# A change to a kernel

A Trainium2 kernel in raw Bass. Each change is traced through the code before it is run; then its result is given, and at the end why.

## The inputs

From the reference program:

~~~python
kernel_name = 'mk_conv_preact_d4_conv_nhwc256_0eda12'
~~~

The reference program's inputs, by name, type and shape:

~~~text
x: float32 [8, 32, 32, 256]
L0_conv_Wq: float32 [256, 256]
L0_conv_Wk: float32 [256, 256]
L0_conv_Wv: float32 [256, 256]
L0_conv_Wo: float32 [256, 256]
L0_conv_ln_g: float32 [32]
L0_conv_ln_b: float32 [32]
L1_conv_W_up: float32 [1024, 256]
L1_conv_conv_w: float32 [512, 1, 4]
L1_conv_conv_b: float32 [512]
L1_conv_Wq: float32 [128, 4, 4]
L1_conv_Wk: float32 [128, 4, 4]
L1_conv_Wv: float32 [128, 4, 4]
L1_conv_W_i: float32 [8, 1536]
L1_conv_b_i: float32 [8]
L1_conv_W_f: float32 [8, 1536]
L1_conv_b_f: float32 [8]
L1_conv_norm_w: float32 [512]
L1_conv_skip: float32 [512]
L1_conv_W_down: float32 [256, 512]
L2_conv_qkv_w: float32 [768, 256]
L2_conv_qkv_b: float32 [768]
L2_conv_proj_w: float32 [256, 256]
L2_conv_proj_b: float32 [256]
L2_conv_rpb: float32 [8, 13, 13]
L3_conv_w_qkv: float32 [768, 256]
L3_conv_w_qn: float32 [32]
L3_conv_w_kn: float32 [32]
L3_conv_w_wp: float32 [16, 256]
L3_conv_b_wp: float32 [16]
L3_conv_w_on: float32 [256]
L3_conv_w_out: float32 [256, 256]
~~~

## The kernel

This version passes the check below. Parts that the changes do not touch are left out, as marked.

~~~python
import concourse.bass as bass
from concourse import mybir
from contextlib import ExitStack
import numpy as np
F32 = mybir.dt.float32
BF16 = mybir.dt.bfloat16
ALU = mybir.AluOpType
ACT = mybir.ActivationFunctionType
AX = mybir.AxisListType
B, SIDE, C = 8, 32, 256
T = SIDE * SIDE
P = 128
NT = T // P
HALVES = C // P
ROWS = P // SIDE
NH = 8
HD = C // NH
BANK = 512
# ... lines 19 to 21 left out
TAPS = 4
WIN = 7
NEG = -1.0e30
MASKW = (2 * (NT - 1) * ROWS + ROWS) * SIDE
class Layer:
    def __init__(self, nc, ctx, tag):
        self.nc, self.ctx, self.tag, self.sems = nc, ctx, tag, []
        self.ps = ctx.enter_context(nc.psum_tensor(tag + "_psum", [P, 8 * BANK], F32))
    def sb(self, name, shape, dt=F32):
        return self.ctx.enter_context(self.nc.sbuf_tensor(self.tag + "_" + name, shape, dt))
# ... lines 32 to 50 left out
def shape_constants():
# ... lines 52 to 54 left out
    part = np.arange(P)
    pr, pc = part // SIDE, part % SIDE
    half = 1.0 / 10000.0 ** np.linspace(0.0, 1.0, HD // 2)
# ... lines 58 to 119 left out
def groupnorm(nc, L, g, x_in, xn, bank, b, load=None):
# ... lines 121 to 191 left out
class Split:
    Q = ((0, 1, 2), (0, 0, 1))
    K = ((0, 0, 0), (1, 2, 1))
    ROWS = 3 * HD
    SLOTS = 4
    def __init__(self, L, parts=None):
# ... lines 198 to 213 left out
    def vector(self, nc, dve, qk, halves=range(HALVES)):
        for g in halves:
            for part in range(2):
                for side in range(2):
                    u = side * HALVES + g
                    dve.wait_ge(self.part_ready, 6 * g + 2 * part + side + 1)
                    if part > 0:
                        dve.wait_ge(self.rest_ready, 4 * g + 2 * (part - 1) + side + 1)
# ... lines 222 to 237 left out
def project(nc, out, w, act, m, n0, n1):
    tiles = w.shape[1]
    for k in range(tiles):
        i = nc.tensor.matmul(out, w[:, k, m * P:(m + 1) * P], act[:, k, n0:n1], start=(k == 0), stop=(k == tiles - 1))
    return i
# ... lines 243 to 247 left out
class Ring:
    def __init__(self, L, order, count, first, width):
        self.at = {name: n for n, name in enumerate(order)}
        self.ps, self.count, self.first, self.width = L.ps, count, first, width
# ... lines 252 to 256 left out
    def region(self, name):
        c0 = self.first + self.where(name)[0] * self.width
        return self.ps[:, c0:c0 + self.width]
# ... lines 260 to 263 left out
    def is_full(self, eng, name):
        s, turn = self.where(name)
        eng.wait_ge(self.full[s], turn + 1)
# ... lines 267 to 269 left out
    def filled(self, name):
        return self.full[self.where(name)[0]]
# ... lines 272 to 275 left out
        def sb(name, shape, dt=F32):
            return nc.sbuf_tensor("shared_" + name, shape, dt).__enter__()
# ... lines 278 to 292 left out
class Groups:
# ... lines 294 to 314 left out
    def combine(self, nc, dve, step):
# ... lines 316 to 321 left out
        nc.vector.tensor_tensor(self.mv[:, :, 1], self.mv[:, :, 1], self.sqm[:, :], ALU.add).then_inc(self.got_moments, 1)
    def average(self, nc, pe, ring, b):
        pe.wait_ge(self.got_moments, b + 1 - self.done)
        ring.may_fill(pe, ("gn", b))
        nc.tensor.matmul(ring.region(("gn", b))[:, 0:2 * HALVES], self.group_mean[:, :],
                         self.mv[:, :, :].rearrange("p h k -> p (h k)"), start=True,
                         stop=True).then_inc(ring.filled(("gn", b)), 1)
    def collect(self, nc, dve, ring, b):
# ... lines 330 to 332 left out
        nc.vector.tensor_scalar(self.negm[:, :], src[:, :, 0], -1.0, 0.0, ALU.mult,
                                ALU.add).then_inc(ring.took(("gn", b)), 1)
    def variance(self, nc, pool, step, ring, b):
# ... lines 336 to 338 left out
        nc.gpsimd.tensor_scalar(self.var[:, :], self.var[:, :], 0.0, 1e-5, ALU.max, ALU.add).then_inc(self.got_var, 1)
# ... lines 340 to 349 left out
TILE = 4
KEYS = TILE + WIN - 1
NKEY = KEYS * KEYS
BANDS = SIDE // TILE
STEP = 4
STEPS = T // TILE ** 2 // STEP
# ... lines 356 to 383 left out
    for H in range(HALF_BATCHES):
# ... lines 385 to 387 left out
def layer0(nc, A, x, y, added, shared):
    with ExitStack() as ctx:
        L = Layer(nc, ctx, "l0")
        PS = L.ps
        ring = Ring(L, layer0_order(), 3, 0, T)
        vstep, pstep = Chain(L.sem("vstep")), Chain(L.sem("pstep"))
# ... lines 394 to 396 left out
        wo = L.sb("wo", [P, HALVES, C])
# ... lines 398 to 420 left out
        sized, weighed, summed = L.sem("sized"), L.sem("weighed"), L.sem("summed")
        o_copied, d_copied, den_ready = L.sem("o_copied"), L.sem("d_copied"), L.sem("den_ready")
# ... lines 423 to 443 left out
        def pair_added(eng, p):
            eng.wait_ge(added[p % 3], 16 * (p // 3 + 1))
# ... lines 446 to 450 left out
        with nc.Block() as block:
# ... lines 452 to 486 left out
            def _(pe):
                def fill(name):
# ... lines 489 to 523 left out
                    i.then_inc(ring.filled(name), 1)
                def scores(H, n):
# ... lines 526 to 528 left out
                    for p in range(2):
# ... lines 530 to 536 left out
                        i.then_inc(ring.filled(name), 1)
                def weigh(N):
# ... lines 539 to 542 left out
                    if J == 0 and N > 0:
                        pe.wait_ge(o_copied, N // NT)
# ... lines 545 to 550 left out
                    i.then_inc(weighed, 1)
# ... lines 552 to 589 left out
            def _(dve):
# ... lines 591 to 607 left out
                def finish_first_key():
# ... lines 609 to 613 left out
                    nc.vector.tensor_tensor(qk[:, 0, 1, :], qk[:, 0, 1, :], sw[:, 1, :], ALU.add).then_inc(rot_done, 1)
# ... lines 615 to 639 left out
                def weight(H, n):
                    N, g, m, J = quad(H, n)
                    s0 = (NT - 1 - J) * ROWS * SIDE + m * BANK
                    if N >= 2:
                        dve.wait_ge(weighed, N - 1)
# ... lines 645 to 686 left out
            def _(act):
                LN_SET = "natural_log_exp_and_others"
                def values(H):
                    name, g = ("v", H), H % HALVES
                    ring.is_full(act, name)
                    nc.scalar.activation(V[:, :, g * P:(g + 1) * P], ring.region(name).rearrange("p (t c) -> p t c", c=P),
                                         ACT.Copy).then_inc(ring.took(name), 1)
# ... lines 694 to 706 left out
                def copy_output(k):
                    g, s = halved(k)
                    act.wait_ge(weighed, (k + 1) * NT)
                    if k % 4 == 2 and k > 4:
                        ring.is_full(act, ("out", k // 4 - 1, 1))
                    nc.scalar.activation(O[:, g, s], PS[:, 6 * BANK:7 * BANK], ACT.Copy).then_inc(o_copied, 1)
                def copy_sums(k):
                    g, s = halved(k)
                    act.wait_ge(summed, (k + 1) * PAIRS)
                    nc.scalar.activation(D[:, g, s], PS[:, 7 * BANK:8 * BANK], ACT.Copy).then_inc(d_copied, 1)
                def squares(H):
                    act.wait_ge(o_copied, 2 * (H + 1))
                    if H > 0:
                        ring.is_full(act, ("var", H - 1))
                    nc.scalar.activation(square[:, :], O[:, H % HALVES, :], ACT.Square).then_inc(squared, 1)
# ... lines 722 to 729 left out
                def gelu(H):
# ... lines 731 to 734 left out
                    nc.scalar.activation(to, O[:, H % HALVES, :], ACT.Gelu, bias=ln_b[:, :], scale=ln_g[:, :]).then_inc(g_ready, 1)
# ... lines 736 to 774 left out
            def _(pool):
# ... lines 776 to 801 left out
                def add_pair(p):
                    pool.wait_ge(sized, 2 * p + 2)
                    nc.gpsimd.dma_start(sizes[:, slot(2 * p), :, :], sizes[:, slot(2 * p + 1), :, :],
                                        accum_op=ALU.add).then_inc(added[p % 3], 16)
# ... lines 806 to 846 left out
        N = u * CHUNKS + t
# ... lines 848 to 853 left out
def layer1(nc, A, x, y, rows_c, rows_e, shared):
    with ExitStack() as ctx:
        L = Layer(nc, ctx, "l1")
        PS = L.ps
        ring = Ring(L, layer1_order(), 3, 0, T)
        vstep, astep, pstep = Chain(L.sem("vstep")), Chain(L.sem("astep")), Chain(L.sem("pstep"))
# ... lines 860 to 915 left out
        arg_ready, exp_ready, qw_ready, pv_done, o_copied, squared, state_ready = (L.sem(n) for n in (
# ... lines 917 to 935 left out
        with nc.Block() as block:
# ... lines 937 to 1010 left out
            def _(pe):
                def pair(name, weights, at):
# ... lines 1013 to 1017 left out
                    m.then_inc(ring.filled(name), 1)
                def fill(name):
# ... lines 1020 to 1032 left out
                    elif kind == "g":
# ... lines 1034 to 1041 left out
                        m.then_inc(ring.filled(name), 1)
                    elif kind == "fi":
# ... lines 1044 to 1048 left out
                        m.then_inc(ring.filled(name), 1)
                    elif kind == "tok":
# ... lines 1051 to 1058 left out
                        nc.tensor.matmul(out[:, NV:NV + IT * CHUNKS], spread[:, :], fades_out[:, :, :], start=False,
                                         stop=True).then_inc(ring.filled(name), 1)
                    elif kind == "r":
                        if name[2] == 0:
# ... lines 1063 to 1065 left out
                            for i in range(IT):
# ... lines 1067 to 1069 left out
                                if i % 2:
                                    m.then_inc(ring.filled(("r", n, i // 2)), 1)
                    else:
# ... lines 1073 to 1078 left out
                        i.then_inc(ring.filled(name), 1)
                def scores(N):
# ... lines 1081 to 1090 left out
                    m.then_inc(ring.filled(name), 1)
                def tokens(N):
# ... lines 1093 to 1101 left out
                    m.then_inc(ring.filled(name), 1)
                def weigh(N):
                    ring.is_taken(pe, ("s", N))
                    ring.is_taken(pe, ("xv", N))
                    if N >= 2:
                        pe.wait_ge(o_copied, N - 1)
# ... lines 1108 to 1120 left out
                def sums(N):
# ... lines 1122 to 1144 left out
                    m.then_inc(ring.filled(name), 1)
# ... lines 1146 to 1175 left out
            def _(dve):
# ... lines 1177 to 1240 left out
                def sums(N):
# ... lines 1242 to 1244 left out
                    if N < LAST:
                        if not last(N):
# ... lines 1247 to 1249 left out
                            else:
# ... lines 1251 to 1253 left out
                                nc.vector.tensor_tensor(state[:, :, :], faded[:, :, :], U, ALU.add).then_inc(state_ready, 1)
# ... lines 1255 to 1267 left out
                def variance(f):
                    ring.is_taken(dve, ("ud", 4 * (f + 1)))
                    dve.wait_ge(n_ready, f + 1)
                    nc.vector.scalar_tensor_tensor(VR[f % 2][:, :], NR[f % 2][:, :], 1.0e36, VR[f % 2][:, :], ALU.min,
                                                   ALU.add).then_inc(var_ready, 1)
                def scale(f):
                    dve.wait_ge(o_copied, 4 * (f + 1))
# ... lines 1275 to 1279 left out
                def skip(f):
                    for i in range(IT):
                        ring.is_taken(dve, ("r", f, i // 2))
                        o = O[f % 2][:, i, :]
                        nc.vector.scalar_tensor_tensor(o, xa[f % 3][:, i, :], cols[:, 1, i:i + 1], o, ALU.mult,
                                                       ALU.add).then_inc(skipped, 1)
# ... lines 1286 to 1292 left out
                def residual(f):
# ... lines 1294 to 1296 left out
                    nc.vector.tensor_tensor(res[f % 2][:, :, :], res[f % 2][:, :, :],
                                            ring.region(name).rearrange("p (m n) -> p m n", m=HALVES), ALU.add).then_inc(ring.took(name), 1)
# ... lines 1299 to 1348 left out
            def _(act):
                def decay(N):
# ... lines 1351 to 1354 left out
                    for h in range(NH):
                        c0 = 2 * t * NH + h
                        i = nc.scalar.activation(E[:, N % 3, h, :], E[:, N % 3, h, :], ACT.Exp, scale=-1.0,
                                                 bias=vals[:, u % 2, c0:c0 + 1])
# ... lines 1359 to 1370 left out
                def up(n, p):
# ... lines 1372 to 1375 left out
                    nc.scalar.activation(xm[n % 2][:, 2 * p:2 * p + 2, TAPS - 1:], ring.region(name).rearrange("p (i n) -> p i n", i=2),
                                         ACT.Copy).then_inc(xm_ready, 1)
                    for a in range(2):
# ... lines 1379 to 1381 left out
                        m = nc.scalar.activation(xa[n % 3][:, i, :], ring.region(name)[:, a * BANK:(a + 1) * BANK], ACT.Identity,
                                                 bias=cols[:, 0, i:i + 1], scale=conv_w[:, i, TAPS - 1:TAPS])
# ... lines 1384 to 1398 left out
                def deviation(f):
                    ring.is_taken(act, ("ud", 4 * f + 3))
                    nc.scalar.activation(NR[f % 2][:, :], NR[f % 2][:, :], ACT.Square, bias=eps[:, :], scale=ROOT_EPS).then_inc(n_ready, 1)
# ... lines 1402 to 1405 left out
                def gates(n):
# ... lines 1407 to 1411 left out
                    nc.scalar.activation(R2[:, :], ring.region(name)[:, 0:BANK], ACT.Identity, bias=gate_b[:, :]).then_inc(ring.took(name), 1)
                def log_sigmoid(n):
# ... lines 1414 to 1416 left out
                    nc.scalar.activation(R0[:, :], R0[:, :], ACT.Ln, bias=1.0).then_inc(ln_ready, 1)
# ... lines 1418 to 1421 left out
                def copy_queries(n, p):
# ... lines 1423 to 1427 left out
                    nc.scalar.activation(qq[n % 2][:, 2 * p:2 * p + 2, :].rearrange("p i n -> p (i n)"), ring.region(name),
                                         ACT.Copy).then_inc(ring.took(name), 1)
                def copy_out(N):
                    u = N // CHUNKS
                    act.wait_ge(pv_done, N + 1)
                    if N % CHUNKS == 0 and u >= 2:
                        ring.is_full(act, ("down", u - 2))
                    bank = PS[:, (6 + N % 2) * BANK:(7 + N % 2) * BANK].rearrange("p (i n) -> p i n", n=P)
                    nc.scalar.activation(sq[:, N % 2, :, :], bank, ACT.Square).then_inc(squared, 1)
                    nc.scalar.activation(O[u % 2][:, :, chunk(N)], bank, ACT.Copy).then_inc(o_copied, 1)
# ... lines 1438 to 1484 left out
            def _(pool):
# ... lines 1486 to 1489 left out
                def row_args(n):
# ... lines 1491 to 1504 left out
                    nc.gpsimd.tensor_tensor(R1[s][:, :], R1[s][:, :], R3[:, :], ALU.add).then_inc(args_ready, 1)
# ... lines 1506 to 1543 left out
class Constants3:
    def __init__(self, shared):
        def sb(name, shape, dt=F32):
            return shared.new("l3_" + name, shape, dt)
        self.b_wp, self.pair, self.w_on, self.w_qk = sb("b_wp", [P, 2]), sb("pair", [P, 2]), sb("w_on", [P, HALVES]), sb("w_qk", [P, 2])
# ... lines 1549 to 1552 left out
        self.raw_outside = shared.space[:, 1664:1664 + STEP * NKEY]
        self.raw_pick = shared.space[:, 1664 + STEP * NKEY:1664 + STEP * NKEY + 32]
    def loads(self, A):
# ... lines 1556 to 1561 stand in the diff
        self.keys = keys
        self.ident = L.sb("ident", [P, P])
        self.q = L.sb("q_blocks", [P, HALVES, T // 16, 32])
# ... lines 1565 to 1572 left out
        self.turned, self.pt_ready, self.weighed = L.sem("turned"), L.sem("pt_ready"), L.sem("weighed")
        self.o_copied = L.sem("o_copied")
        self.v_stored = L.sem("v_stored")
        self.v_loaded = [L.sem(f"v_loaded{s}") for s in range(slots)]
    def start_row(self, t):
        return 4 * t if self.side > SIDE else min(max(4 * t - WIN // 2, 0), SIDE - KEYS)
# ... lines 1579 to 1583 left out
    def strip(self, N, s):
        r = 64 * (s % 2 ^ N % 2)
        return slice(r, r + 64), self.ps[32 * s:32 * s + 32, N % 2 * BANK:N % 2 * BANK + STEP * NKEY]
    def scores(self, nc, pe, N, add=None):
# ... lines 1588 to 1590 left out
        if add is not None:
            for M in (N, N + 1):
                for s in range(4):
                    rows, out = self.strip(M, s)
                    nc.tensor.matmul(out, add[0][rows, :], add[1][rows, :], start=True, stop=False)
        for i in range(STEP):
            for M in (N, N + 1):
                _, tr, tc = self.tile(M, i)
                r0, k0 = self.start_row(tr), self.start_row(tc)
                for s in range(4):
                    rows, out = self.strip(M, s)
                    image = self.keys[b % 2][rows, s // 2, :].rearrange("p (r c) -> p r c", c=self.side)
                    m = nc.tensor.matmul(out[:, i * NKEY:(i + 1) * NKEY], self.q[rows, s // 2, tr * BANDS + tc, :],
                                         image[:, r0:r0 + KEYS, k0:k0 + KEYS], start=add is None,
                                         stop=add is None or i == STEP - 1)
                if i == STEP - 1:
                    m.then_inc(self.s_ready, 1)
    def turn(self, nc, pe, N):
        pe.wait_ge(self.p_ready, N + 1)
        if N >= 2:
            pe.wait_ge(self.pt_ready, N - 1)
        for i in range(STEP):
            c0 = (2 + N % 2) * BANK + i * P
            m = nc.tensor.transpose(self.ps[0:NKEY, c0:c0 + P], self.logits[:, N % 4, i, :], self.ident[:, :])
        m.then_inc(self.turned, 1)
# ... lines 1616 to 1623 stand in the diff
                for a in range(4):
                    h = 4 * g + a
                    out = self.ps[a * HD:(a + 1) * HD, (4 + g) * BANK:(5 + g) * BANK].rearrange("p (r c) -> p r c", c=SIDE)
                    r0 = tr % 4 * TILE
                    m = nc.tensor.matmul(out[:, r0:r0 + TILE, tc * TILE:(tc + 1) * TILE],
                                         self.v[0:NKEY, N % self.slots, i, h * HD:(h + 1) * HD],
                                         self.pt[0:NKEY, N % 2, i * P + self.place(N, h) * 16:i * P + (self.place(N, h) + 1) * 16],
                                         start=True, stop=True)
        m.then_inc(self.weighed, 1)
    def add_and_low(self, nc, dve, N, adds, gain):
        dve.wait_ge(self.s_ready, N + 1)
        if N >= 4:
            dve.wait_ge(self.turned, N - 3)
        for i in range(STEP):
            c0 = N % 2 * BANK + i * NKEY
            nc.vector.tensor_tensor_reduce(out=self.logits[:, N % 4, i, :], in0=self.ps[:, c0:c0 + NKEY], in1=adds(N, i),
                                           scale=-gain, scalar=3.0e38, op0=ALU.add, op1=ALU.min,
# ... lines 1641 to 1644 left out
    def copy_turned(self, nc, dve, N):
        dve.wait_ge(self.turned, N + 1)
        if N >= 2:
            dve.wait_ge(self.weighed, N - 1)
        nc.vector.tensor_copy(self.pt[0:NKEY, N % 2, :],
                              self.ps[0:NKEY, (2 + N % 2) * BANK:(3 + N % 2) * BANK]).then_inc(self.pt_ready, 1)
    def exps(self, nc, act, N):
        for i in range(STEP):
            act.wait_ge(self.l_ready, STEP * N + i + 1)
            e = self.logits[:, N % 4, i, :]
            nc.scalar.activation(e, e, ACT.Exp, scale=-1.0, bias=self.low[:, N % 4, i:i + 1],
# ... lines 1656 to 1661 left out
    def gather(self, sp, N):
        if N >= self.slots:
            sp.wait_ge(self.weighed, N - self.slots + 1)
        for i in range(STEP):
            b, tr, tc = self.tile(N, i)
# ... lines 1667 to 1695 left out
def layer2(nc, A, x, y, vimg, shared, x_other, c3, vimg3):
    with ExitStack() as ctx:
        L = Layer(nc, ctx, "l2")
        PS = L.ps
        ring = Ring(L, layer2_order(), 2, 6 * BANK, BANK)
        vstep, pstep = Chain(L.sem("vstep")), Chain(L.sem("pstep"))
        wqkv = space1(shared)[-1]
        wo = L.sb("w_proj", [P, HALVES, C])
        qkv_b = L.sb("qkv_b", [P, 3 * HALVES])
        proj_b = L.sb("proj_b", [P, HALVES])
        bias = L.sb("bias", [P, 12, NKEY])
# ... lines 1707 to 1713 left out
        OT = L.sb("OT", [P, HALVES, T])
# ... lines 1715 to 1720 left out
        with nc.Block() as block:
            @block.sync
            def _(sp):
# ... lines 1724 to 1734 left out
                sp.dma_start(wo[:, :, :], A["L2_WprojT"].rearrange("(k p) n -> p k n", k=HALVES)).then_inc(rest_loaded, 16)
                sp.dma_start(bias[:, :, :].rearrange("p k n -> p (k n)"), A["L2_bias"]).then_inc(rest_loaded, 16)
# ... lines 1737 to 1748 left out
                for b in range(B):
                    for n in range(STEPS):
# ... lines 1751 to 1763 left out
                        M = b * STEPS + n + w.slots - 3
# ... lines 1765 to 1773 left out
            def _(pe):
                def values(b, j):
# ... lines 1776 to 1781 left out
                    i.then_inc(ring.filled(name), 1)
                def queries(b, half, g):
# ... lines 1784 to 1787 left out
                    for q in range(4):
                        for k in range(HALVES):
                            band = xn[:, k, (4 * half + q) * P:(4 * half + q + 1) * P]
                            i = nc.tensor.matmul(ring.region(name)[:, q * P:(q + 1) * P], wqkv[:, k, g * P:(g + 1) * P],
                                                 band.rearrange("p (r t c) -> p t r c", r=TILE, c=TILE), start=(k == 0),
                                                 stop=(k == HALVES - 1))
                    i.then_inc(ring.filled(name), 1)
                def unit(name, m, half):
                    if name[1] > 0:
                        pe.wait_ge(xn_ready, 4 * (name[1] - 1) + 2 * half + 2)
                    ring.may_fill(pe, name)
# ... lines 1799 to 1805 stand in the diff
                    values(0, j)
                for g in range(HALVES):
                    queries(0, 0, g)
                for u in range(4):
# ... lines 1810 to 1844 left out
            def _(dve):
                def to_image(b, u):
# ... lines 1847 to 1849 left out
                    nc.vector.tensor_scalar(keys[b % 2][:, g, half * BANK:(half + 1) * BANK], ring.region(name),
                                            qkv_b[:, HALVES + g:HALVES + g + 1], None, ALU.add).then_inc(ring.took(name), 1)
                def residual(b, half, m):
# ... lines 1853 to 1855 left out
                    nc.vector.scalar_tensor_tensor(norm.x(b)[:, m, s], ring.region(name), proj_b[:, m:m + 1],
                                                   norm.x(b)[:, m, s], ALU.add, ALU.add).then_inc(ring.took(name), 1)
                def table(N, i):
                    _, tr, tc = w.tile(N, i)
# ... lines 1860 to 1868 left out
                for N in range(B * STEPS + 2):
# ... lines 1870 to 1880 left out
                    if (b, n) == (1, 8):
                        dve.wait_ge(c_loaded, 16 * len(c3.loads(A)))
                        dve.wait_ge(c_ready, 1)
                        for r in range(2):
                            rows = slice(64 * r, 64 * r + 16)
                            nc.vector.tensor_copy(c3.outside[rows, :], c3.raw_outside[rows, :])
                        nc.vector.tensor_copy(c3.pick[:, :], c3.raw_pick)
                        nc.vector.scalar_tensor_tensor(c3.w_qk[:, 0:1], c3.w_qk[:, 0:1], HD ** -0.5 / GAIN, c3.w_qk[:, 1:2], ALU.mult,
# ... lines 1889 to 1898 left out
            def _(act):
                def to_blocks(b, half, g):
                    name = ("q", b, half, g)
                    ring.is_full(act, name)
                    for j in range(2):
                        to = w.q[:, g, half * 32:(half + 1) * 32, j * 16:(j + 1) * 16]
                        i = nc.scalar.activation(to, ring.region(name).rearrange("p (t q) -> p t q", q=16), ACT.Identity,
                                                 bias=q_bias[:, g, j:j + 1], scale=pair[:, j:j + 1])
                    i.then_inc(ring.took(name), 1)
                def values(b, j):
                    name = ("v", b, j)
                    ring.is_full(act, name)
                    if b > 0:
# ... lines 1912 to 1925 stand in the diff
                act.dma_start(pair[:, :], A["pair"]).then_inc(rest_loaded, 16)
                nc.scalar.preload_act_table_set("natural_log_exp_and_others")
                for j in range(4):
# ... lines 1929 to 1932 left out
                for N in range(B * STEPS):
# ... lines 1934 to 1938 left out
                        norm.root(nc, act, b + 1)
                    if b + 1 < B:
                        if 4 <= n < 8:
# ... lines 1942 to 1952 stand in the diff
                    norm.apply(nc, pool, xn, b, j % 2, slice(j // 2 * BANK, (j // 2 + 1) * BANK)).then_inc(xn_ready, 1)
                for N in range(B * STEPS + 1):
                    b, n = N // STEPS, N % STEPS
# ... lines 1956 to 2010 left out
def layer3(nc, A, x, out, vimg, shared, x_other, c3):
    with ExitStack() as ctx:
        L = Layer(nc, ctx, "l3")
        PS = L.ps
        order = layer3_order()
        ring = Ring(L, order, 2, 6 * BANK, BANK)
        silu_at = {name: n for n, name in enumerate(name for name in order if name[0] in ("v", "k", "q", "out"))}
        silu_names = list(silu_at)
        vstep, astep, pstep = Chain(L.sem("vstep")), Chain(L.sem("astep")), Chain(L.sem("pstep"))
        wqkv, wwp = space2(shared)
        wo = L.sb("w_out", [P, HALVES, C])
        b_wp, pair, w_on, w_qk, eps4 = c3.b_wp, c3.pair, c3.w_on, c3.w_qk, c3.eps4
# ... lines 2023 to 2026 left out
        sq_q = shared.view(1664 + SOFTS * STEP * NKEY, 4, BANK)
        tanh = L.sb("tanh", [P, 2, BANK])
        square = L.sb("square", [P, 3, BANK])
# ... lines 2030 to 2036 stand in the diff
        args = L.sb("args", [P, 2, T // 16])
        sharp = L.sb("sharp", [P, 2, T // 16])
        border = L.sb("border", [P, 2, T // 16])
# ... lines 2040 to 2048 left out
        o_squared, or_ready, z_ready, added = L.sem("o_squared"), L.sem("or_ready"), L.sem("z_ready"), L.sem("added")
# ... lines 2050 to 2053 left out
        with nc.Block() as block:
            @block.sync
            def _(sp):
                def load(b):
                    sp.dma_start(norm.x(b)[:, :, :], x[b, :, :, :]).then_inc(norm.loaded[b % 3], 16)
                def store_values(b, j):
                    ring.is_taken(sp, ("v", b, j))
                    for t in range(2):
                        row = 8 * j + 4 * t + WIN // 2
                        dst = bass.AP(vimg[b % 2].tensor, (row * IMAGE + WIN // 2) * C, [[IMAGE * C, 4], [1, SIDE * C]])
                        sp.dma_start(dst, vs[:, 2 * j + t, :]).then_inc(w.v_stored, 16)
                def spread_args(b, half):
# ... lines 2066 to 2068 left out
                    for k in range(2):
                        for s in range(4):
                            t0, r0 = half * 32 + s * BANDS, 32 * s + k * NH
                            sp.dma_start(args[:, k, t0:t0 + BANDS], wp_out[r0:r0 + NH, half, :, :]).then_inc(wp_loaded, 16)
                def store(b, half):
                    sp.wait_ge(added, 4 * b + 2 * half + 2)
# ... lines 2075 to 2078 left out
                sp.dma_start(wo[:, :, :], in_halves(A["L3_WoutT"])).then_inc(rest_loaded, 16)
# ... lines 2080 to 2088 left out
                for b in range(B + 1):
                    for n in range(STEPS):
                        M = b * STEPS + n + w.slots - 3
# ... lines 2092 to 2107 left out
            def _(pe):
                def tile_order(name, stationary, half):
# ... lines 2110 to 2113 left out
                    for q in range(4):
                        for k in range(HALVES):
                            band = xn[:, k, (4 * half + q) * P:(4 * half + q + 1) * P]
                            i = nc.tensor.matmul(ring.region(name)[0:rows, q * P:(q + 1) * P], stationary[k],
                                                 band.rearrange("p (r t c) -> p t r c", r=TILE, c=TILE), start=(k == 0),
                                                 stop=(k == HALVES - 1))
                    i.then_inc(ring.filled(name), 1)
                def unit(name):
                    kind, b = name[0], name[1]
                    if kind == "wp":
# ... lines 2124 to 2126 left out
                        for e in range(2):
                            for k in range(HALVES):
                                for q in range(4):
                                    band = xn[:, k, (4 * name[2] + q) * P:(4 * name[2] + q + 1) * P]
                                    band = band.rearrange("p (r e t c) -> p e t r c", r=TILE, e=2, c=TILE)[:, e]
                                    to = ring.region(name)[32 * q:32 * q + 32, e * 64:(e + 1) * 64]
                                    i = nc.tensor.matmul(to, wwp[:, k, 32 * e:32 * e + 32], band, start=(k == 0), stop=(k == HALVES - 1))
                        i.then_inc(ring.filled(name), 1)
                    elif kind == "q":
                        tile_order(name, [wqkv[:, k, name[3] * P:(name[3] + 1) * P] for k in range(HALVES)], name[2])
                    elif kind == "v":
# ... lines 2138 to 2142 left out
                        i.then_inc(ring.filled(name), 1)
                    elif kind == "k":
# ... lines 2145 to 2147 left out
                        ring.may_fill(pe, name)
                        project(nc, ring.region(name), wqkv, xn, HALVES + g, half * BANK, (half + 1) * BANK).then_inc(ring.filled(name), 1)
                    else:
# ... lines 2151 to 2157 stand in the diff
                    ring.may_fill(pe, name)
                    nc.tensor.matmul(ring.region(name), head_mean[:, :], square[:, j % 3, :], start=True,
                                     stop=True).then_inc(ring.filled(name), 1)
                def turn_values(b, half, g):
# ... lines 2162 to 2168 left out
                    i.then_inc(ring.filled(name), 1)
                def out_mean(b, half):
                    name = ("om", b, half)
                    pe.wait_ge(o_squared, 4 * b + 2 * half + 2)
                    ring.may_fill(pe, name)
                    for g in range(HALVES):
                        i = nc.tensor.matmul(ring.region(name), all_mean[:, :], osq[:, g, :], start=(g == 0), stop=(g == 1))
                    i.then_inc(ring.filled(name), 1)
# ... lines 2177 to 2216 left out
            def _(dve):
                def silu(name):
# ... lines 2219 to 2236 left out
                    elif kind == "k":
                        g, half = name[2] % 2, name[2] // 2
                        image = keys[b % 2][:, g, :].rearrange("p (r c) -> p r c", c=IMAGE)
                        r0 = WIN // 2 + 16 * half
                        to = image[:, r0:r0 + 16, WIN // 2:WIN // 2 + SIDE]
# ... lines 2242 to 2245 left out
                    else:
                        if 4 * b + 2 * name[2] + name[3] >= 2:
                            dve.wait_ge(added, 4 * b + 2 * name[2] + name[3] - 1)
                        to = osq[:, name[3], :]
                    src = ring.region(name)
                    if kind == "k":
                        t = t.rearrange("p (r c) -> p r c", c=SIDE)
                        src = src.rearrange("p (r c) -> p r c", c=SIDE)
                    nc.vector.scalar_tensor_tensor(to, t, 1.0, src, ALU.add, ALU.mult).then_inc(ring.took(name), 1)
                    if kind == "out":
                        half, m = name[2], name[3]
                        s = slice(half * BANK, (half + 1) * BANK)
                        ring.is_taken(dve, name)
                        nc.vector.scalar_tensor_tensor(norm.x(b)[:, m, s], osq[:, m, :], 0.5, norm.x(b)[:, m, s], ALU.mult,
                                                       ALU.add).then_inc(added, 1)
                def wp_silu(b, half):
                    dve.wait_ge(wp_tanh, 2 * b + half + 1)
                    nc.vector.scalar_tensor_tensor(wp_in[:, half, :], rec[:, half, 0:P], 1.0, wp_in[:, half, :], ALU.add,
                                                   ALU.mult).then_inc(wp_mult, 1)
                def scale_key(b, u):
                    g, half = u % 2, u // 2
                    dve.wait_ge(r_ready, 8 * b + u + 3)
                    r0 = WIN // 2 + 16 * half
                    k = keys[b % 2][:, g, :].rearrange("p (r c) -> p r c", c=IMAGE)[:, r0:r0 + 16, WIN // 2:WIN // 2 + SIDE]
                    nc.vector.scalar_tensor_tensor(k, k, w_qk[:, 0:1], rec[:, (u + 2) % 4, :].rearrange("p (r c) -> p r c", c=SIDE),
                                                   ALU.mult, ALU.mult).then_inc(k_done, 1)
                def finish(b, half, g):
# ... lines 2273 to 2282 stand in the diff
                    dve.wait_ge(r_ready, 8 * b + j + 1)
                    if b > 0:
                        dve.wait_ge(w.s_ready, STEPS * (b - 1) + STEPS // 2 * (half + 1))
# ... lines 2286 to 2339 left out
            def _(act):
# ... lines 2341 to 2363 left out
                def squares(b, j):
# ... lines 2365 to 2371 left out
                    if MEANS[j][0] == "k":
                        u = number_of(j)
                        r0 = WIN // 2 + 16 * (u // 2)
                        k = keys[b % 2][:, u % 2, :].rearrange("p (r c) -> p r c", c=IMAGE)[:, r0:r0 + 16, WIN // 2:WIN // 2 + SIDE]
                        nc.scalar.activation(to.rearrange("p (r c) -> p r c", c=SIDE), k, ACT.Square).then_inc(sq_ready, 1)
                    else:
                        nc.scalar.activation(to, sq_q[:, number_of(j), :], ACT.Square).then_inc(sq_ready, 1)
                def root_of_mean(b, j):
# ... lines 2380 to 2390 left out
                    nc.scalar.activation(rec[:, j % 4, :], ring.region(name), ACT.Ln, bias=eps4[:, :]).then_inc(ring.took(name), 1)
                    ring.is_taken(act, name)
                    nc.scalar.activation(rec[:, j % 4, :], rec[:, j % 4, :], ACT.Exp, scale=-0.5).then_inc(r_ready, 1)
                def copy_values(b, half, g):
                    name = ("vT", b, half, g)
                    H = 2 * b + half
                    ring.is_full(act, name)
# ... lines 2398 to 2417 stand in the diff
                    ring.is_full(act, name)
                    if H > 0:
                        act.wait_ge(z_ready, 2 * H)
                    nc.scalar.activation(orec[:, :], ring.region(name), ACT.Ln, bias=eps4[:, :]).then_inc(ring.took(name), 1)
                    ring.is_taken(act, name)
                    nc.scalar.activation(orec[:, :], orec[:, :], ACT.Exp, scale=-0.5).then_inc(or_ready, 1)
# ... lines 2424 to 2440 left out
                for N in range(B * STEPS + 10):
                    b, n = step_of(N)
                    if n == 4:
# ... lines 2444 to 2449 stand in the diff
                            copy_values(b, 0, 1)
                            copy_values(b, 1, 0)
                        if n == 2:
                            copy_values(b, 1, 1)
# ... lines 2454 to 2460 stand in the diff
                        root_of_out(b - 1, 1)
                    if n == 5 and b + 1 < B:
                        wp_sigmoid(b + 1, 0)
                        wp_sigmoid(b + 1, 1)
                    for u in layer3_units(n):
# ... lines 2466 to 2472 stand in the diff
                                soften(b * STEPS + k)
                    if n == 11 and b < B:
                        nc.scalar.preload_act_table_set("natural_log_exp_and_others")
# ... lines 2476 to 2483 left out
            def _(pool):
                def affine(b):
                    s = b % 2
                    pool.wait_ge(wp_loaded, 256 * (b + 1))
                    pstep(pool, nc.gpsimd.tensor_scalar(sharp[:, s, :], args[:, 1, :], -9.5 / 4, -(9.5 / 2 + 0.5) / 2, ALU.mult, ALU.add))
                    pstep(pool, nc.gpsimd.tensor_scalar(width[:, :], args[:, 0, :], -MAXD / 2, -(MAXD / 2 + 0.5), ALU.mult, ALU.add))
# ... lines 2490 to 2492 left out
                def soft_args(M):
                    if M >= SOFTS:
                        pool.wait_ge(w.l_ready, STEP * (M - SOFTS + 1))
                    for i in range(STEP):
                        b, tr, tc = w.tile(M, i)
                        t = tr * BANDS + tc
                        m = nc.gpsimd.tensor_scalar(soft[:, M % SOFTS, i * NKEY:(i + 1) * NKEY], dist[:, :],
                                                    sharp[:, b % 2, t:t + 1], border[:, b % 2, t:t + 1], ALU.mult, ALU.add)
                    m.then_inc(arg_ready, 1)
                def apply(b):
# ... lines 2503 to 2505 left out
                    for j in range(4):
                        norm.apply(nc, pool, xn, b, j % 2, slice(j // 2 * BANK, (j // 2 + 1) * BANK)).then_inc(xn_ready, 1)
# ... lines 2508 to 2526 left out
def build(nc, A):
# ... lines 2528 to 2531 left out
    added = [nc.semaphore(f"added{s}").__enter__() for s in range(3)]
# ... lines 2533 to 2596 left out
~~~

## The check

Each version is built for the chip and then run in the instruction-level simulator with its race detector on. The run must end, and the outputs must be finite and agree with the reference within bounds. A version can fail by a data race, a semaphore race, a deadlock, NaN or inf, wrong values, a read of memory that it has not written, or a refusal by the build. The simulator fills memory that was never written with NaN and refuses most reads of bytes that still belong to an earlier tile.

## Change 1, to the kernel above

~~~diff
--- before.py
+++ after.py
@@ -1556,6 +1556,7 @@
         return [(self.b_wp[:, :], A["L3_b_wp"]), (self.pair[:, :], A["pair"]), (self.w_on[:, :], A["L3_w_on"]),
                 (self.w_qk[:, :], A["L3_w_qk"]), (self.head_mean[:, :], A["head_mean"]), (self.dist[:, :], A["dist"]),
                 (self.raw_outside[0:16, :], A["outside"]), (self.raw_outside[64:80, :], A["outside"]), (self.raw_pick, A["pick"])]
+ROWS = STEPS // 4
 class Tiles:
     def __init__(self, L, keys, side, vimg, slots):
         self.ps, self.side, self.vimg, self.slots = L.ps, side, vimg, slots
@@ -1616,8 +1617,8 @@
     def weigh(self, nc, pe, N):
         pe.wait_ge(self.pt_ready, N + 1)
         pe.wait_ge(self.v_loaded[N % self.slots], 16 * STEP * (N // self.slots + 1))
-        if N % (STEPS // 2) == 0 and N > 0:
-            pe.wait_ge(self.o_copied, HALVES * (N // (STEPS // 2)))
+        if N % 2 == 0 and N >= STEPS // 2:
+            pe.wait_ge(self.o_copied, N // 2 - ROWS + 1)
         for i in range(STEP):
             _, tr, tc = self.tile(N, i)
             for g in range(HALVES):
@@ -1799,7 +1800,7 @@
                     project(nc, ring.region(name), wqkv, xn, m, half * BANK, (half + 1) * BANK).then_inc(ring.filled(name), 1)
                 def project_out(b, half, m):
                     name = ("out", b, half, m)
-                    pe.wait_ge(w.o_copied, 4 * b + 2 * half + 2)
+                    pe.wait_ge(w.o_copied, ROWS * (2 * b + half + 1))
                     ring.may_fill(pe, name)
                     project(nc, ring.region(name), wo, OT, m, half * BANK, (half + 1) * BANK).then_inc(ring.filled(name), 1)
                 for j in range(4):
@@ -1912,14 +1913,16 @@
                         act.wait_ge(w.v_stored, 64 * b)
                     nc.scalar.activation(vs[:, 2 * j:2 * j + 2, :].rearrange("p t c -> p (t c)"), ring.region(name),
                                          ACT.Copy).then_inc(ring.took(name), 1)
-                def copy_out(H):
-                    b, half = H // 2, H % 2
-                    act.wait_ge(w.weighed, STEPS // 2 * (H + 1))
-                    if b > 0:
+                def copy_row(R):
+                    b, half, r = R // (2 * ROWS), R // ROWS % 2, R % ROWS
+                    act.wait_ge(w.weighed, 2 * R + 2)
+                    if b > 0 and r == 0:
                         ring.is_full(act, ("out", b - 1, half, 1))
                     for g in range(HALVES):
-                        nc.scalar.activation(OT[:, g, half * BANK:(half + 1) * BANK], PS[:, (4 + g) * BANK:(5 + g) * BANK],
-                                             ACT.Identity, bias=qkv_b[:, 2 * HALVES + g:2 * HALVES + g + 1]).then_inc(w.o_copied, 1)
+                        i = nc.scalar.activation(OT[:, g, half * BANK + r * P:half * BANK + (r + 1) * P],
+                                                 PS[:, (4 + g) * BANK + r * P:(4 + g) * BANK + (r + 1) * P],
+                                                 ACT.Identity, bias=qkv_b[:, 2 * HALVES + g:2 * HALVES + g + 1])
+                    i.then_inc(w.o_copied, 1)
                 act.dma_start(w.ident[:, :], A["ident"]).then_inc(rest_loaded, 16)
                 act.dma_start(qkv_b[:, :], A["L2_qkv_b"]).then_inc(rest_loaded, 16)
                 act.dma_start(proj_b[:, :], A["L2_proj_b"]).then_inc(rest_loaded, 16)
@@ -1942,11 +1945,12 @@
                             values(b + 1, n - 4)
                         if n in (8, 9):
                             to_blocks(b + 1, 0, n - 8)
-                    if n == 10:
-                        copy_out(2 * b)
-                    if n == 2 and b > 0:
-                        copy_out(2 * b - 1)
-                copy_out(2 * B - 1)
+                    if N % 2 and N >= 5 and (N - 5) // 2 % ROWS < ROWS - 1:
+                        copy_row((N - 5) // 2)
+                    if N % 2 == 0 and N >= 4 and (N - 4) // 2 % ROWS == ROWS - 1:
+                        copy_row((N - 4) // 2)
+                for R in (2 * ROWS * B - 2, 2 * ROWS * B - 1):
+                    copy_row(R)
             @block.gpsimd
             def _(pool):
                 def apply(b, j):
@@ -2030,7 +2034,7 @@
         rec = L.sb("rec", [P, 4, BANK])
         vs = L.sb("V", [P, NT, C])
         VT = L.sb("VT", [P, 3, HALVES, BANK])
-        OT = L.sb("OT", [P, HALVES, T])
+        OT = [L.sb(f"OT{s}", [P, HALVES, T]) for s in range(2)]
         osq = L.sb("O_square", [P, HALVES, BANK])
         orec = L.sb("O_rec", [P, BANK])
         soft = shared.view(1664, SOFTS, STEP * NKEY)
@@ -2151,7 +2155,7 @@
                         half, m = name[2], name[3]
                         pe.wait_ge(z_ready, 4 * b + 2 * half + 2)
                         ring.may_fill(pe, name)
-                        project(nc, ring.region(name), wo, OT, m, half * BANK, (half + 1) * BANK).then_inc(ring.filled(name), 1)
+                        project(nc, ring.region(name), wo, OT[b % 2], m, half * BANK, (half + 1) * BANK).then_inc(ring.filled(name), 1)
                 def mean(b, j):
                     name = ("mean", b, j)
                     pe.wait_ge(sq_ready, 8 * b + j + 1)
@@ -2273,10 +2277,10 @@
                     s = slice(half * BANK, (half + 1) * BANK)
                     H = 2 * b + half
                     dve.wait_ge(or_ready, H + 1)
-                    vstep(dve, nc.vector.scalar_tensor_tensor(OT[:, g, s], OT[:, g, s], w_on[:, g:g + 1], orec[:, :], ALU.mult,
-                                                              ALU.mult))
+                    o = OT[b % 2][:, g, s]
+                    vstep(dve, nc.vector.scalar_tensor_tensor(o, o, w_on[:, g:g + 1], orec[:, :], ALU.mult, ALU.mult))
                     ring.is_taken(dve, ("vT", b, half, g))
-                    nc.vector.tensor_tensor(OT[:, g, s], OT[:, g, s], VT[:, H % 3, g, :], ALU.add).then_inc(z_ready, 1)
+                    nc.vector.tensor_tensor(o, o, VT[:, H % 3, g, :], ALU.add).then_inc(z_ready, 1)
                 def scale_query(b, j):
                     u = number_of(j)
                     half, g = u // 2, u % 2
@@ -2398,20 +2402,23 @@
                     if H >= 3:
                         act.wait_ge(z_ready, 2 * (H - 2))
                     nc.scalar.activation(VT[:, H % 3, g, :], ring.region(name), ACT.Copy, scale=0.5).then_inc(ring.took(name), 1)
-                def copy_out(b, half):
+                def copy_row(R):
+                    b, half, r = R // (2 * ROWS), R // ROWS % 2, R % ROWS
+                    act.wait_ge(w.weighed, 2 * R + 2)
+                    if b > 1 and r == 0:
+                        act.wait_ge(added, 4 * (b - 1))
+                    banks = PS[:, 4 * BANK:6 * BANK].rearrange("p (g n) -> p g n", g=HALVES)
+                    nc.scalar.activation(OT[b % 2][:, :, half * BANK + r * P:half * BANK + (r + 1) * P],
+                                         banks[:, :, r * P:(r + 1) * P], ACT.Copy).then_inc(w.o_copied, 1)
+                def square_out(b, half):
                     H = 2 * b + half
-                    act.wait_ge(w.weighed, STEPS // 2 * (H + 1))
                     if b > 0:
                         act.wait_ge(added, 4 * b)
                     if H > 0:
                         ring.is_full(act, ("om", (H - 1) // 2, (H - 1) % 2))
-                    s = slice(half * BANK, (half + 1) * BANK)
+                    act.wait_ge(w.o_copied, ROWS * (H + 1))
                     for g in range(HALVES):
-                        bank = PS[:, (4 + g) * BANK:(5 + g) * BANK]
-                        nc.scalar.activation(OT[:, g, s], bank, ACT.Copy).then_inc(w.o_copied, 1)
-                    for g in range(HALVES):
-                        act.wait_ge(w.o_copied, 2 * H + g + 1)
-                        nc.scalar.activation(osq[:, g, :], OT[:, g, s], ACT.Square).then_inc(o_squared, 1)
+                        nc.scalar.activation(osq[:, g, :], OT[b % 2][:, g, half * BANK:(half + 1) * BANK], ACT.Square).then_inc(o_squared, 1)
                 def root_of_out(b, half):
                     name = ("om", b, half)
                     H = 2 * b + half
@@ -2444,6 +2451,9 @@
                         nc.scalar.preload_act_table_set("exp_and_others")
                     if b < B:
                         w.exps(nc, act, N)
+                    if N % 2 and N >= 5 and (N - 5) // 2 % ROWS < ROWS - 1 and (N - 5) // 2 < 2 * ROWS * B:
+                        copy_row((N - 5) // 2)
+                    if b < B:
                         if n == 0:
                             copy_values(b, 0, 0)
                         if n == 1:
@@ -2454,7 +2464,8 @@
                     if n == 0 and 0 < b < B:
                         root_of_mean(b, 7)
                     if n == 2 and b > 0:
-                        copy_out(b - 1, 1)
+                        copy_row(2 * ROWS * b - 1)
+                        square_out(b - 1, 1)
                     if n == 2 and b + 1 < B:
                         norm.root(nc, act, b + 1)
                     if n == 3 and b > 0:
@@ -2466,7 +2477,8 @@
                         if unit_name(u, b) is not None:
                             tanh_of(unit_name(u, b))
                     if n == 10 and b < B:
-                        copy_out(b, 0)
+                        copy_row(2 * ROWS * b + ROWS - 1)
+                        square_out(b, 0)
                     if b < B:
                         for k in range(*SOFT_PLAN.get(n, (0, 0))):
                             if b * STEPS + k < B * STEPS:
~~~

### Trace

1. The hunks, in order.
- H1 adds a module-level `ROWS = STEPS // 4`.
- H2, `Tiles.weigh`: the `o_copied` wait moves from every 8th step to every even step with N >= 8. It touches PSUM banks 4 and 5.
- H3, layer2 `project_out`: the `o_copied` target becomes `ROWS * (2 * b + half + 1)`.
- H4, layer2: `copy_out(H)` becomes `copy_row(R)`, 128 columns per bank, one increment per row.
- H5, layer2: a new ScalarE schedule of `copy_row`.
- H6 to H8, layer3: `OT` becomes two buffers indexed by `b % 2`, in `project` and `finish`.
- H9, layer3: `copy_out` splits into `copy_row` and `square_out`.
- H10 to H12, layer3: the schedule of those two.

2. H1. `T = 1024`, `TILE = 4`, `STEP = 4`, so `STEPS = 1024 // 16 // 4 = 16` and the new `ROWS` is 4. The earlier `ROWS = P // SIDE` is 128 // 32 = 4. Layer0's `s0 = (NT - 1 - J) * ROWS * SIDE` reads the same value. `Split.ROWS` is a class attribute and is untouched.

3. What `weigh(N)` writes. `BANDS = 8` tiles per tile row and 4 tiles per step give two steps per tile row. The output is `out[:, r0:r0 + TILE, ...]` with `r0 = tr % 4 * TILE`, which is columns (tr % 4)·128 to +128 of bank `4 + g`, for both g. The loop over `a` covers partitions 0 to 127. `tile()` is left out; the change itself takes row R as steps 2R and 2R+1, matching `act.wait_ge(w.weighed, 2 * R + 2)`. Every step writes both banks on all four quadrants.

4. Is the reuse of the same columns guarded? Row R shares columns with row R−4. `weigh(8)` waits for `o_copied >= 8 // 2 - 4 + 1 = 1`, which is row 0 copied. `weigh(10)` waits for 2, `weigh(64)` for 29 (row 28), `weigh(126)` for 60 (row 59, against row 63). Odd steps follow the even step on TensorE's queue, where matmuls start in program order. By byte address the overwrite is guarded.

5. Layer2 row schedule. Odd N: N=5 copies row 0, N=7 row 1, N=9 row 2, N=11 is skipped (3 % 4 = 3). Even N=10 copies (10−4)//2 = 3. N=13 copies row 4. At the end N=123 gives row 59, skipped and copied at N=122; N=125 gives 60, N=127 gives 61, N=126 gives 61 % 4 = 1 and copies nothing. The tail copies 62 and 63. All 64 rows are copied once, in ascending order, so `o_copied` ends at 64. `project_out(7, 1)` waits for 4·16 = 64, and `project_out(0, 0)` for 4. The counts agree.

6. Is `copy_row` kept apart from later `weigh` steps in the same bank? `copy_row(0)` waits for `weighed >= 2` only, then reads columns 0 to 127 of banks 4 and 5 on all 128 partitions. `weigh(2)` to `weigh(7)` write columns 128 to 511 of the same banks. Their waits are `pt_ready`, `v_loaded`, and no `o_copied` wait, since N < 8. In the other direction, `copy_row(0)` waits on no `weighed` value above 2.

7. Does a chain order them indirectly? `copy_row(0)` is issued in step N=5. `exps(5)` waits on `l_ready`, which `add_and_low(5)` raises after `s_ready >= 6` and `turned >= 2`. `weigh(4)` needs `pt_ready >= 5`, from `turn(4)`, from `p_ready >= 5`; the producer of `p_ready` is left out, and its index concerns step 4. `copy_row` increments only `o_copied`. The TensorE step order is left out as well. For the pair to be ordered, every `weigh` would have to finish before the copy or start after it; no printed wait does this for steps 2 to 5. In the steady state `weigh(10)` needs only row 1 copied, and `copy_row(3)` at N=10 needs `weighed >= 8`, so `weigh(8)` (row 0 copied suffices) and `weigh(9)` can write columns 0 to 127 while row 3 is read from columns 384 to 511.

8. Do disjoint columns make this safe? The Trainium skill, PSUM — Partial Sum Buffer, states that a TensorE write and a ScalarE read in one bank and quadrant raise `PSUM_COLLISION` even at different addresses, that only different quadrants or banks run clean, and that guards must go by bank and quadrant. Here both parties cover all four quadrants of banks 4 and 5. The removed waits gave exclusion: the old copy ran after `weighed >= 8(H+1)`, and the next `weigh`, at N = 8(H+1), waited for both copies. With those gone, the read and the writes are unordered: a bank conflict, first in layer2, batch 0.

9. Accumulation bits. Each `weigh` matmul has `start=True, stop=True`. The same page states that this clears bits and not data, so rows awaiting a copy keep their values.

10. Layer2 `OT` reuse. `ring.is_full(act, ("out", b - 1, half, 1))` now runs at r = 0; rows 1 to 3 are issued after that wait on the same queue. The m=1 projection is the last reader named by the old code, so the overwrite stays behind it. One increment on the g=1 activation covers both: the PSUM page gives ScalarE's queue as strict FIFO.

11. Layer2 deadlock. The wait for `out(b-1, 0, 1)` moves from n=10 to n=5, and for `out(b-1, 1, 1)` from n=2 of the next batch to n=13. Where TensorE issues `project_out` is left out, so a cycle cannot be shown. `weigh(8)` needs the copy issued at N=5, which needs only `weighed >= 2`; that pair has no cycle.

12. Layer3 schedule. Odd N copies rows 0, 1, 2 at N=5, 7, 9; n=10 copies row 8b+3; N=13, 15, 17 copy rows 4, 5, 6; n=2 of the next batch (N=18) copies row 8b−1 = 7. For b=8, N=129 copies row 62 and N=130 row 63. The order ascends. `square_out` waits for `o_copied >= 4(H+1)`, which orders its read of `OT` after the copies on the same engine. The bank overlap of step 7 repeats here.

13. Layer3 double buffer. `OT[b % 2]` is rewritten for b > 1 after `added >= 4 * (b - 1)`, which is all four outputs of batch b−2; each `added` follows the taking of its `out` region, hence the projection's read. `finish(b, half, g)` reads after `or_ready`, downstream of `square_out`. `osq` keeps both old waits. The operand `banks[:, :, r * P:(r + 1) * P]` has shape [128, 2, 128] with a 512-element step along the partition, fp32, matching the destination. The second `OT` adds 2·1024·4 = 8 KiB per partition; the total cannot be formed because most allocations are left out.

14. Ranking. The semaphore counts close, and byte-level reuse closes. A refusal for space and a layer2 cycle rest on lines left out and are not shown. The printed lines do show ScalarE reading banks 4 and 5 in `copy_row` while TensorE's `weigh` writes other columns of the same banks and quadrants with no wait between them, in both layers and on every row. The forecast is a data race by PSUM bank conflict, first at `copy_row(0)` in layer2.

Verdict before the run: it fails with a data race (chance of passing: 17 in 100).

### Result

The version failed with a data race.

~~~text
PsumBankConflict: PSUM bank conflict (core 0): Activation READ(l2_psum) and the earlier PE WRITE(l2_psum) both use PSUM bank 4, partitions 0-31, and nothing orders them: the earlier instruction is PE instruction #7495 and engine Activation is only synchronized with PE instructions through #7482.
Prior Instruction I-20113 :  PE Matmult out=[dt.float32@l2_psum_set+2180:[[4096, 32], [32, 4], [1, 4]]] in=[dt.float32@l2_PT_set+128:[[1024, 100], [1, 16]], dt.float32@l2_V_windows_set+2304:[[8192, 100], [1, 32]]] start_tensor_calc=True stop_tensor_calc=True tile_size=(128, 32) tile_position=(0, 0) 
Current Instruction I-29719 : ACT Activation wait:S[l2_weighed]>=2 out=[dt.float32@l2_OT_set:[[2048, 128], [1, 128]]] in=[dt.float32@l2_psum_set+2048:[[4096, 128], [1, 128]], dt.float32@l2_qkv_b_set+4:[[6, 128], [1, 1]], 1, 0] func=ActivationFunctionType.Identity 
~~~

## Trying a fix

Steps 6 to 8 already found this fault. The message's read of l2_psum+2048, waiting l2_weighed>=2, is copy_row(0). PE #7495 writes l2_psum+2180, row 1 columns of bank 4, while ScalarE knows PE only through #7482. A repair must separate neighbouring rows by bank, in both layers.

~~~diff
--- before.py
+++ after.py
@@ -1618,6 +1618,6 @@
         pe.wait_ge(self.pt_ready, N + 1)
         pe.wait_ge(self.v_loaded[N % self.slots], 16 * STEP * (N // self.slots + 1))
-        if N % 2 == 0 and N >= STEPS // 2:
-            pe.wait_ge(self.o_copied, N // 2 - ROWS + 1)
+        if N % 2 == 0 and N >= 4:
+            pe.wait_ge(self.o_copied, N // 2 - 1)
         for i in range(STEP):
             _, tr, tc = self.tile(N, i)
@@ -1625,7 +1625,7 @@
                 for a in range(4):
                     h = 4 * g + a
-                    out = self.ps[a * HD:(a + 1) * HD, (4 + g) * BANK:(5 + g) * BANK].rearrange("p (r c) -> p r c", c=SIDE)
-                    r0 = tr % 4 * TILE
-                    m = nc.tensor.matmul(out[:, r0:r0 + TILE, tc * TILE:(tc + 1) * TILE],
+                    c0 = (4 + tr % 2) * BANK + g * P
+                    out = self.ps[a * HD:(a + 1) * HD, c0:c0 + P].rearrange("p (r c) -> p r c", c=SIDE)
+                    m = nc.tensor.matmul(out[:, :, tc * TILE:(tc + 1) * TILE],
                                          self.v[0:NKEY, N % self.slots, i, h * HD:(h + 1) * HD],
                                          self.pt[0:NKEY, N % 2, i * P + self.place(N, h) * 16:i * P + (self.place(N, h) + 1) * 16],
@@ -1921,5 +1921,5 @@
                     for g in range(HALVES):
                         i = nc.scalar.activation(OT[:, g, half * BANK + r * P:half * BANK + (r + 1) * P],
-                                                 PS[:, (4 + g) * BANK + r * P:(4 + g) * BANK + (r + 1) * P],
+                                                 PS[:, (4 + R % 2) * BANK + g * P:(4 + R % 2) * BANK + (g + 1) * P],
                                                  ACT.Identity, bias=qkv_b[:, 2 * HALVES + g:2 * HALVES + g + 1])
                     i.then_inc(w.o_copied, 1)
@@ -2408,7 +2408,8 @@
                     if b > 1 and r == 0:
                         act.wait_ge(added, 4 * (b - 1))
-                    banks = PS[:, 4 * BANK:6 * BANK].rearrange("p (g n) -> p g n", g=HALVES)
+                    c0 = (4 + R % 2) * BANK
+                    row = PS[:, c0:c0 + HALVES * P].rearrange("p (g n) -> p g n", g=HALVES)
                     nc.scalar.activation(OT[b % 2][:, :, half * BANK + r * P:half * BANK + (r + 1) * P],
-                                         banks[:, :, r * P:(r + 1) * P], ACT.Copy).then_inc(w.o_copied, 1)
+                                         row, ACT.Copy).then_inc(w.o_copied, 1)
                 def square_out(b, half):
                     H = 2 * b + half
~~~

Row R now fills 256 columns of bank 4 + R % 2, so its copy meets only row R+1 in the other bank. Row R+2 waits for o_copied >= R+1, and row R's copy waits for weighed >= 2R+2. Space and counts stay as they were. The new risk is a cycle: weigh(4) needs the copy issued after exps(5), and the TensorE order is left out. The old weigh(8) waited for a copy issued at step 10, so the slack is likely enough. Chance of passing: 84 in 100.

The patched version passed the check.

The run confirms that parity banks and `N // 2 - 1` order each copy against the steps in its bank, and that no cycle arises; it was not run on a chip. That the steps of row R have `tr % 2` equal to `R % 2` rests on `tile()`, which is left out; the pass fits it. The "must" before the patch is too strong: separate banks are one repair, and waits that order each copy against every `weigh` in its bank, as in the original kernel, are another. The patch cures the fault in both layers. Copies by row, their schedule and layer3's second `OT` stay. It gives up room: row R+2 waits for row R's copy, where the change made row R+4 wait, and half of each bank is unused. No layer was tested alone.

## Why change 1 failed

The rule comes from the Trainium skill, PSUM — Partial Sum Buffer: two engines must be ordered per bank and quadrant, even on disjoint columns.

By that page, a chip raises `PSUM_COLLISION` and returns mostly wrong reads when the two accesses overlap in time (not run).

The trace in hindsight. Steps 6 and 8 decided it. Step 14's "on every row" is false: row 63 waits for `weighed >= 128`, after the last `weigh`, so at most 63 of 64 rows are exposed. Steps 3, 7 and 12 rested on left-out lines (`tile()`, the `p_ready` producer, `step_of`); the offset 2180 fits step 3. Step 13's space doubt closed with the first run, since that version built. Step 11's open cycle closed with the passing run: the patched version keeps those waits at n = 5 and 13 and ends. The layer3 overlap of step 12 was never reached by the failing run; the patched version removes it.

To carry over. When a PSUM evacuation is split into smaller pieces to overlap with matmuls, check that the piece being read and the piece being written lie in different banks or quadrants, or that waits order them in both directions. Where the pieces share a bank and quadrant, waits that guard only reuse of the same columns are not enough.
